# A change to a kernel

A Trainium2 kernel in raw Bass. Each change is traced through the code before it is run; then its result is given, and at the end why.

## The inputs

From the reference program:

~~~python
kernel_name = 'mk_decoder_preln_d1_seqx_r8_d85b9a'
~~~

The reference program's inputs, by name, type and shape:

~~~text
x: float32 [16, 56, 128]
ctx_1024: float32 [16, 1500, 128]
fside_BxS2_0: float32 [16, 1500]
L0_attn_qkv_w: float32 [384, 128]
L0_attn_qkv_b: float32 [384]
L0_attn_proj_w: float32 [128, 128]
L0_attn_proj_b: float32 [128]
L0_xattn_Wq: float32 [128, 128]
L0_xattn_Wk: float32 [128, 128]
L0_xattn_Wv: float32 [128, 128]
L0_xattn_Wo: float32 [128, 128]
L0_ffn_Wg: float32 [128, 32]
L0_ffn_W1: float32 [32, 128, 64]
L0_ffn_W2: float32 [32, 64, 128]
L0_ffn_W3: float32 [32, 128, 64]
L0_ffn_Ws1: float32 [128, 128]
L0_ffn_Ws2: float32 [128, 128]
L0_ffn_Ws3: float32 [128, 128]
~~~

## The kernel

This version passes the check below. Parts that the changes do not touch are left out, as marked.

~~~python
from contextlib import ExitStack
import numpy as np
import concourse.bass as bass
from concourse import mybir
from concourse.alu_op_type import AluOpType as ALU
F32 = mybir.dt.float32
F16 = mybir.dt.float16
U32 = mybir.dt.uint32
ACT = mybir.ActivationFunctionType
AX = mybir.AxisListType
B, S, D, H = 16, 56, 128, 16
HD = D // H
NKEY, KT = 1500, 12
KP = NKEY // KT
T = B * S
TT = T // 128
G = 4
HG = H // G
BIG = 32768.0
TWO_BIGS = float(np.array([BIG, BIG], np.float16).view(np.float32)[0])
SQ = float(HD) ** 0.5
SCALE = 1.0 / SQ
VW = H * (HD + 1)
NE, TOPK, HE = 32, 4, 64
CAP = 4 * T * TOPK // NE
NP = NE // 2
NW = 4
CH = NKEY // 3
ROUNDS = 6
ND = KT // 2
MAXROW = 127
HI_ROW, LO_ROW = 3, 7
# ... lines 33 to 40 stand in the diff
MISC = ["V0", "V1", "sel", "K0", "tr", "K1", "mt", "K2", "V2"]
SMALL = {2: "sel", 3: "tr", 4: "mt"}
# ... lines 43 to 58 left out
def misc_index(r, c, use):
    i = 3 * r + c if isinstance(r, int) else c
# ... lines 61 to 66 stand in the diff
    return (1, d + 3) if d < 3 else (2, d - 3)
def self_uses(j):
# ... lines 69 to 75 left out
def build(nc, x_d, ctx_d, bias_d, qkv_w, qkv_b, proj_w, proj_b, wq, wk, wv, wo,
          wg, w1, w2, w3, ws1, ws2, ws3, out_d):
    with ExitStack() as stack:
        sb = lambda n, s, d: stack.enter_context(nc.sbuf_tensor(n, s, d))
# ... lines 80 to 87 stand in the diff
        zero = sb("zero", [128, 1, 1], F32)
        ones_h = sb("ones_h", [128, 128], F16)
        before = sb("before", [128, 128], F16)
        pairsel = sb("pairsel", [128, NP, 2, HE], F16)
        expert_no = sb("expert_no", [128, NE], F32)
        wnat = sb("wnat", [128, 8, 128], F32)
# ... lines 94 to 103 stand in the diff
        xn = sb("xn", [128, TT, D], F32)
        stats = sb("stats", [128, TT, 6], F32)
# ... lines 106 to 108 left out
        xt1 = sb("xt1", [128, T], F16)
        xt2 = sb("xt2", [128, T], F16)
# ... lines 111 to 123 stand in the diff
        ch = sb("ch", [128, 2, KT, D], F16)
        ct = [sb(f"ct{n}", [128, 2, KT, 128], F16) for n in range(3)]
        k32 = sb("k32", [128, NKEY], F32)
        k12 = sb("k12", [128, 2, NKEY], F16)
# ... lines 128 to 142 stand in the diff
        heads = sb("heads", [S, 144], F32)
# ... lines 144 to 165 left out
        ps = stack.enter_context(nc.psum_tensor("ps", [128, 8, 512], F32))
# ... lines 167 to 169 left out
        mxb = ps[:, 2:6, :]
# ... lines 171 to 177 stand in the diff
        mask_ok = sem("mask_ok")
        w_loaded = sem("w_loaded")
        b_loaded = sem("b_loaded")
        x_loaded = sem("x_loaded")
        bias_loaded = sem("bias_loaded")
        wt_psum = sem("wt_psum")
        wt1_ok = sem("wt1_ok")
        wt2_ok = sem("wt2_ok")
# ... lines 186 to 188 left out
        xt_psum = sem("xt_psum")
# ... lines 190 to 205 stand in the diff
        mself_ok = sem("mself_ok")
        mselft_psum = sem("mselft_psum")
        mselfr_ok = sem("mselfr_ok")
        mself_row = sem("mself_row")
        st_done = sem("st_done")
# ... lines 211 to 215 left out
        misc_done = sem("misc_done")
        misc_read = sem("misc_read")
# ... lines 218 to 220 left out
        xb_ok = sem("xb_ok")
        x_ok = sem("x_ok")
        bias_step = sem("bias_step")
        brow_ok = sem("brow_ok")
        ctx_loaded = [sem(f"ctx_loaded{n}") for n in range(2)]
        ch_ok = [sem(f"ch{part}_ok") for part in (1, 2)]
# ... lines 227 to 231 left out
        mrow_in = [sem(f"mrow_in{n}") for n in range(3)]
# ... lines 233 to 261 left out
        X = ((0, 512), (512, T))
        OUT_TILES = ((0, HALF // 128), (HALF // 128, TT))
        SELF_W, CROSS_W = 0, 4
        def by_group(w):
            return w.rearrange("p (g j e) -> p g j e", g=G, j=HG)
        def by_column(w):
            return w.rearrange("p (j e g) -> p g j e", j=HG, g=G)
        def split_matmul(out, a1, a2, b1, b2):
            nc.tensor.matmul(out, a1, b1, start=True, stop=False)
            nc.tensor.matmul(out, a1, b2, start=False, stop=False)
            return nc.tensor.matmul(out, a2, b1, start=False, stop=True)
# ... lines 273 to 284 left out
        def scores_before(r, c):
            return B + 2 * KT * (3 * r + c)
# ... lines 287 to 293 stand in the diff
            sp.dma_start(xs[:], x_d.rearrange("b s d -> (b s) d").rearrange("(j p) d -> p j d", p=128)
                         ).then_inc(x_loaded, 16)
# ... lines 296 to 310 stand in the diff
                if b >= 2:
                    sp.wait_ge(ch_ok[1], b - 1)
                else:
                    sp.wait_ge(ctx_clear, 1)
                sp.dma_start(ctx[b % 2][0:KP], ctx_d[b].rearrange("(p t) d -> p t d", t=KT)
                             ).then_inc(ctx_loaded[b % 2], 16)
            def transpose_ctx(b):
                if b >= B:
                    return
                if b >= 3:
                    sp.wait_ge(*use_filled(0, b - 3, "V2"))
                for part in range(2):
                    sp.wait_ge(ch_ok[part], b + 1)
                    if part:
                        sp.wait_ge(*turned(0, 0, b))
                    elif b:
# ... lines 327 to 348 stand in the diff
                else:
                    sp.wait_ge(k_ok, 3 * b)
                for row, part in ((0, 0), (1, 1), (2, 0)):
# ... lines 352 to 359 stand in the diff
            sp.wait_ge(big_ok, 1)
# ... lines 361 to 363 left out
            transpose_ctx(1)
# ... lines 365 to 383 stand in the diff
                for k, w in enumerate((a, b_, c_)):
# ... lines 385 to 387 left out
            sp.wait_ge(st_done, scores_before(0, B - 2))
# ... lines 389 to 407 left out
            sp.wait_ge(out_ok, 32)
        @block.gpsimd
        def _(pool):
            steps = [0]
            def step(ins):
                steps[0] += 1
                ins.then_inc(const_step, 1)
                pool.wait_ge(const_step, steps[0])
# ... lines 416 to 431 stand in the diff
            pool.wait_ge(ctx_clear, 1)
# ... lines 433 to 453 left out
            def split_keys(b, j):
                if b >= B:
                    return
                cols = slice(CH * j, CH * j + CH)
# ... lines 458 to 463 left out
                pool.wait_ge(k_step, 3 * (b - 1) + j + 1)
# ... lines 465 to 504 stand in the diff
                last = select(out=pairsel[:], in_=pairsel[:], compare_op=ALU.not_equal, fill=1.0, base=-row0,
                              pattern=[[-2, NP], [-1, 2], [0, HE]], channel_multiplier=1)
# ... lines 507 to 545 left out
        def _(pe):
# ... lines 547 to 559 left out
            def project(weight, half, bank, done):
                cols = slice(HALF * half, HALF * half + HALF)
                split_matmul(ps[:, bank, 0:HALF], wt1[:, weight], wt2[:, weight],
                             xt1[:, cols], xt2[:, cols]).then_inc(done, 1)
# ... lines 564 to 596 left out
            for half in range(2):
# ... lines 598 to 643 stand in the diff
                    mm(obank[32 * quad:32 * quad + 27, 0:168], vt[0:keys, 27 * quad:27 * quad + 27],
                       pt[0:keys, 168 * quad:168 * quad + 168], start=first, stop=last_, skip_group_check=True)
                for quad in range(4):
                    done = mm(obank[32 * quad:32 * quad + 9, 168:224], vt[0:keys, 108 + 9 * quad:117 + 9 * quad],
                              pt[0:keys, 672 + S * quad:672 + S * quad + S], start=False, stop=last_,
                              skip_group_check=True)
                done.then_inc(pv_done, 1)
            def pick_heads():
# ... lines 652 to 654 left out
                last.then_inc(misc_done, 1)
            def self_step(r, c):
                j, k = 2 * r + c, c % 2
                if self_live(r, c):
                    tokens = bass.ds(S * j, S)
                    if not (isinstance(r, int) and j < 2):
# ... lines 661 to 668 stand in the diff
                        pe.wait_ge(vself_ok, j - 1)
                    mm(mbank[k][0:S, 0:D], xt1[:, tokens], wt1[:, SELF_W + 2], start=True, stop=False)
# ... lines 671 to 673 left out
                if self_live(r, c - 3):
                    pe.wait_ge(misc_read, self_index(r, c, "tr"))
                    tr(misc[:, 0:128], tok[:], ident[:]).then_inc(misc_done, 1)
# ... lines 677 to 710 left out
            def max_round(r, c, off, k):
                b, n = 3 * r + c + off, (c + off) % 3
                part, cols = k // 2, slice(CH * (k // 2), CH * (k // 2) + CH)
# ... lines 714 to 716 left out
                for j in range(HG):
                    if j % 2 == 0 and not (isinstance(r, int) and b == 0 and k == 0):
# ... lines 719 to 727 stand in the diff
            def pv_tile(r, c, t):
                pe.wait_ge(exp_done, scores_before(r, c) + 2 * t + 2)
                if t == 0:
                    pe.wait_ge(misc_read, uses_before(r, c))
                    pe.wait_ge(o_read, B + 3 * r + c)
                times_v(v[c % 3][:, t], p[t % 4], KP, t == 0, t == KT - 1)
            def scores(r, c, s, halves=(0, 1)):
                if s == 0:
                    pe.wait_ge(mrow_in[c % 3], 16 * (r + c // 3 + 1))
                for half in halves:
                    pe.wait_ge(exp_done, scores_before(r, c) + 2 * s + half - 1)
# ... lines 739 to 745 stand in the diff
                if not used(r, c, use):
# ... lines 747 to 752 left out
                pe.wait_ge(misc_read, misc_index(r, c, use))
# ... lines 754 to 759 left out
            def small_use(r, c, use):
                if not used(r, c, use):
                    return
                pe.wait_ge(misc_read, misc_index(r, c, use))
# ... lines 764 to 766 left out
                elif use == "tr":
                    pe.wait_ge(tok_ok, 3 * r + c + 1)
# ... lines 769 to 775 stand in the diff
                        small_use(r, c, SMALL[d])
# ... lines 777 to 867 left out
            for half, (a, z) in enumerate(OUT_TILES):
                pe.wait_ge(yt_ok, half + 1)
                for j in range(a, z):
                    last = tr(ps[:, half, 128 * (j - a):128 * (j - a) + 128], yt[:, 128 * j:128 * j + 128], ident[:])
                last.then_inc(yt_psum, 1)
# ... lines 873 to 890 stand in the diff
                if n == 2:
                    A(xt32[:, a:z], ps[:, bank, 0:z - a], ACT.Copy)
# ... lines 893 to 924 stand in the diff
                if early(r, c):
                    A(k12[:, 0, cols], use_bank(r, c, f"K{j}")[:, 0:CH], ACT.Copy).then_inc(k1_ok, 1)
# ... lines 927 to 929 left out
                A(k32[:, cols], misc[:, 0:CH], ACT.Copy).then_inc(misc_read, 1)
            def take_values(r, c, j):
                act.wait_ge(*use_filled(r, c, f"V{j}"))
                A(v[c % 3][0:KP, 4 * j:4 * j + 4, :].rearrange("p t (h e) -> p t h e", h=H)[:, :, :, 0:HD],
                  use_bank(r, c, f"V{j}")[0:KP, :].rearrange("p (t h e) -> p t h e", t=4, h=H), ACT.Copy
                  ).then_inc(use_read(r, c, "V0")[0], 1)
            take = {"K": take_keys, "V": take_values}
# ... lines 937 to 944 stand in the diff
                take[use[0]](0, 0, int(use[1]))
            def self_step(r, c):
                j, k = 2 * r + c, c % 2
                if self_live(r, c):
                    act.wait_ge(st_done, j + 1)
                    if not (isinstance(r, int) and j < 2):
                        act.wait_ge(pv_done, j - 1)
                    A(p[k][0:S].rearrange("p (a c) -> p a c", a=2), sbank[k][0:S, :, 0:448], ACT.Exp,
                      scale=SCALE).then_inc(exp_done, 1)
# ... lines 954 to 963 left out
                if isinstance(r, int) and j == OUT_STEP + 4:
                    act.wait_ge(q_psum, 3)
                    A(q1[:, 0:HALF], ps[:, 5, 0:HALF], ACT.Copy).then_inc(q1_ok, 1)
# ... lines 967 to 970 left out
            for c in (0, 1, 2):
                self_step(0, c)
            for j in range(3, B + 3):
                self_step(j // 2, j % 2)
            for use in ("K0", "K1", "K2"):
                take[use[0]](0, 1, int(use[1]))
            norm_out(1, 1, 1, xt_psum, 4)
            act.wait_ge(pv_done, B)
            def exponential(r, c, s, half):
                tile = B + KT * (3 * r + c) + s
                act.wait_ge(st_done, scores_before(r, c) + 2 * s + half + 1)
# ... lines 982 to 985 left out
            def iteration(r, c):
                i = 3 * r + c
                for d in range(ND):
                    use = SMALL.get(d)
                    if use and used(r, c, use):
                        act.wait_ge(misc_done, misc_index(r, c, use) + 1)
                        if use == "sel":
                            act.wait_ge(tok_ok, 3 * r + c)
                            A(heads[:], misc[0:S, 0:144], ACT.Copy).then_inc(misc_read, 1)
# ... lines 995 to 1001 stand in the diff
                    use = LARGE[d]
# ... lines 1003 to 1054 left out
        def _(dve):
# ... lines 1056 to 1068 left out
            def norm_apply(n, half):
                dve.wait_ge(rstd_ok, 2 * n + half + 1)
                for j in range(*TILES[half]):
                    V.tensor_scalar(xn[:, j], xs[:, j], mv[:, j, 0:1], rstd[:, j:j + 1],
                                    ALU.subtract, ALU.mult).then_inc(xn_ok, 1)
            def norm_out(n, half, bank, done):
                a, z = X[half]
                dve.wait_ge(xt1_ok, 2 * n + half + 1)
# ... lines 1077 to 1164 stand in the diff
                dve.wait_ge(norm_step, batches + 1)
                V.tensor_tensor(tok[0:S, 0:96].rearrange("p (a k e) -> p k a e", a=4, k=3), part[:, 0:3, :, 0:HD],
                                rec[:, 0:3, :].rearrange("p k (a o) -> p k a o", o=1).to_broadcast([S, 3, 4, HD]),
                                ALU.mult)
                V.tensor_tensor(tok[0:S, 96:128].rearrange("p (a e) -> p a e", a=4), part[:, 3, :, 0:HD],
                                rec[:, 3, :].rearrange("p (a o) -> p a o", o=1).to_broadcast([S, 4, HD]),
                                ALU.mult).then_inc(done, 1)
            def self_step(r, c):
                j, k = 2 * r + c, c % 2
                if self_live(r, c):
# ... lines 1175 to 1177 left out
                    V.tensor_tensor(v[2][0:S, k].rearrange("p (h e) -> p h e", h=H)[:, :, 0:HD],
                                    mbank[k][0:S, 0:D].rearrange("p (h e) -> p h e", h=H),
                                    bv[:].rearrange("p (h e) -> p h e", h=H), ALU.add).then_inc(vself_ok, 1)
# ... lines 1181 to 1186 stand in the diff
                    add_to_x(TILES[0], misc, misc_read)
                    dve.wait_ge(misc_read, self_index(r, c, "out") + 1)
# ... lines 1189 to 1210 left out
            def step(ins):
                steps[0] += 1
                ins.then_inc(rt_step, 1)
                dve.wait_ge(rt_step, steps[0])
# ... lines 1215 to 1351 left out
def kernel(**inputs):
# ... lines 1353 to 1358 left out
    for name in _INS:
        a = _np.ascontiguousarray(inputs[name])
        arrays[f"in_{name}"] = a
        args.append(nc.dram_tensor(f"in_{name}", a.shape, _mybir.dt.from_np(a.dtype), kind="ExternalInput").ap())
    out = nc.dram_tensor("out", (B, S, D), _mybir.dt.float32, kind="ExternalOutput").ap()
    (x, ctx, bias, qkv_w, qkv_b, proj_w, proj_b, wq, wk, wv, wo, wg, w1, w2, w3, ws1, ws2, ws3) = args
# ... lines 1365 to 1367 left out
~~~

## The check

Each version is built for the chip and then run in the instruction-level simulator with its race detector on. The run must end, and the outputs must be finite and agree with the reference within bounds. A version can fail by a data race, a semaphore race, a deadlock, NaN or inf, wrong values, a read of memory that it has not written, or a refusal by the build. The simulator fills memory that was never written with NaN and refuses most reads of bytes that still belong to an earlier tile. The race detector takes semaphore waits and drains, with what follows from them, as order. Queue order serves between TensorE's matmuls and transposes, except in the row-tile case below; on another engine it does not order a compute instruction's write after an earlier compute instruction's read, whatever the distance. It also counts as data races, when nothing orders them, two engines on one PSUM bank and 32-partition quadrant, reads included; two matmuls from different row tiles of one tiling mode into one bank and quadrant; and two Pool instructions in which different Q7 cores both read or both write the same 16 partitions, the cores being counted from each operand's start partition. A wait on an engine's compute instruction covers its earlier compute instructions. Most reads of SBUF or PSUM bytes last written under another tensor's name are refused, padding included.

## Change 1, to the kernel above

~~~diff
--- before.py
+++ after.py
@@ -33,8 +33,7 @@
 EPS = 1e-5
 HALF = T // 2
 NFIRST, NREST = 4, 4 * (G - 1)
-PARTS = [((0, 4), (4, B)), ((0, 4), (4, B // 2), (B // 2, B))]
-SELF_ROWS = 97
+PARTS = [((0, B // 2), (B // 2, B)), ((0, 4), (4, B // 2), (B // 2, B))]
 EARLY = 1
 OUT_STEP = 13
 PREP = ["K0", "K1", "K2", "V0", "V1", "V2"]
@@ -61,6 +60,8 @@
     return uses_before(r, c) + [u for u in MISC if used(0, i, u)].index(use)
 def batch_index(r, c, use):
     return misc_index(r, c - OFFSET[use[0]], use)
+def part_of(b):
+    return [a <= b < z for a, z in PARTS[1]].index(True)
 def early(r, c):
     return isinstance(r, int) and 3 * r + c < EARLY
 def round_of(d):
@@ -80,8 +81,6 @@
         sem = lambda n: stack.enter_context(nc.semaphore(n))
         ident = sb("ident", [128, 128], F32)
         identh = sb("identh", [128, 128], F16)
-        grp = sb("grp", [128, G, HG], F32)
-        headmask = sb("headmask", [128, HG], F32)
         blockmask = sb("blockmask", [128, G], F32)
         pick = sb("pick", [128, 3, 4, 9], F32)
         mhalf = sb("mhalf", [128, TT], F32)
@@ -94,10 +93,8 @@
         wt32 = sb("wt32", [128, 2, 128], F32)
         wt1 = sb("wt1", [128, 8, 128], F16)
         wt2 = sb("wt2", [128, 8, 128], F16)
-        wk3 = sb("wk3", [128, 2, G, 3, 32], F16)
         wg_sb = sb("wg_sb", [128, NE], F32)
         bq = sb("bq", [128, 2], F32)
-        bk = sb("bk", [96, G], F32)
         bv = sb("bv", [S, D], F32)
         bp = sb("bp", [128, D], F32)
         xs = sb("xs", [128, TT, D], F32)
@@ -111,13 +108,14 @@
         q1 = sb("q1", [128, T], F16)
         q2 = sb("q2", [128, T], F16)
         attn = sb("attn", [128, T], F32)
-        qs_rows = sb("qs", [128, B, H, S], F16)
-        qs = qs_rows[0:SELF_ROWS]
+        qall = sb("qall", [128, G, B, HG, S], F16)
+        qconst = sb("qconst", [32, HG * G * S], F16)
+        row_fill = sb("row_fill", [128, 2], F32)
+        row_sum = sb("row_sum", [128, 9], F32)
         late = sb("late", [128, 2, T], F32)
         qd = [late[:].rearrange("p a t -> p (a t)").bitcast(F16).rearrange("p (b h q) -> p b h q", b=B, h=HG),
               sb("qd2", [128, B, HG, S], F16)[:]]
         xt32, yt = late[:, 0], late[:, 1]
-        qsb = [sb(f"qsb{n}", [128, H, S], F16) for n in range(3)]
         ks = [sb(f"ks{n}", [128, G, NKEY], F16) for n in range(3)]
         kself = ks[2][:, :, 0:T]
         ctx = [sb(f"ctx{n}", [128, KT, D], F32) for n in range(2)]
@@ -128,15 +126,18 @@
         v = [sb(f"v{n}", [128, KT, VW], F32) for n in range(3)]
         braw = k32[0:48]
         brow = sb("brow", [48, NKEY], F16)
+        braw_rows = braw.rearrange("b (p t) -> b t p", t=KT)
+        brow_rows = brow[:].rearrange("b (t p) -> b t p", t=KT)
+        bias_lo = brow_rows[32:48]
         p = [sb(f"p{n}", [128, H * S], F32) for n in range(2)]
         p.append(wnat[:].rearrange("p n d -> p (n d)")[:, 0:H * S])
-        p.append(qs_rows[:].rearrange("p b h q -> p (b h q)").bitcast(F32)[:, 0:H * S])
+        p.append(sb("p3", [128, H * S], F32))
         mx = sb("mx", [120, 8, 3], F32)
         mcol = sb("mcol", [120, H], F32)
         fold = sb("fold", [120, S], F32)
-        mrow = sb("mrow", [H, S], F16)
-        mself = sb("mself", [112, B, 8], F32)
-        mrow_self = sb("mrow_self", [128, 112], F16)
+        mrow = sb("mrow", [G, HG * S], F16)
+        mself = sb("mself", [120, 2, B, HG], F32)
+        mrow_self = sb("mrow_self", [128, 2 * S], F16)
         osb = sb("osb", [128, 224], F32)
         rec = sb("rec", [S, 4, 4], F32)
         tok = sb("tok", [128, D], F32)
@@ -171,7 +172,11 @@
         misc = ps[:, 6, :]
         obank = ps[:, 7, :]
         ident_ok = sem("ident_ok")
-        grp_ok = sem("grp_ok")
+        row_sum_ok = sem("row_sum_ok")
+        row_fill_ok = sem("row_fill_ok")
+        qconst_ok = sem("qconst_ok")
+        kfill_ok = sem("kfill_ok")
+        qfill_ok = sem("qfill_ok")
         const_ok = sem("const_ok")
         big_ok = sem("big_ok")
         const_step = sem("const_step")
@@ -190,16 +195,15 @@
         xt1_ok = sem("xt1_ok")
         xt2_ok = sem("xt2_ok")
         q_psum = sem("q_psum")
-        bk_psum = sem("bk_psum")
         k_psum = sem("k_psum")
         q1_ok = sem("q1_ok")
         q2_ok = sem("q2_ok")
-        bk_ok = sem("bk_ok")
-        ks1_ok = sem("ks1_ok")
-        ks2_ok = sem("ks2_ok")
+        kself1_ok = sem("kself1_ok")
+        kself2_ok = sem("kself2_ok")
+        kself_in = sem("kself_in")
         qd_ok = [sem(f"qd_ok{n}") for n in range(3)]
         qs_ok = [sem(f"qs_ok{n}") for n in range(2)]
-        qsb_ok = [sem(f"qsb_ok{n}") for n in range(3)]
+        qx_ok = [sem(f"qx_ok{n}") for n in range(3)]
         vself_psum = sem("vself_psum")
         vself_ok = sem("vself_ok")
         mself_psum = sem("mself_psum")
@@ -287,7 +291,8 @@
         def keys_in(r, c):
             return ks_ok[c % 3], 5 * 16 * (r + c // 3 + 1)
         def queries_in(r, c):
-            return qsb_ok[c % 3], 3 * 16 * (r + c // 3 + 1)
+            k = part_of(3 * r + c)
+            return qx_ok[k], 3 * 16
         block = stack.enter_context(nc.Block())
         @block.sync
         def _(sp):
@@ -296,15 +301,18 @@
             sp.dma_start(wnat[:, 0:3, :], qkv_w.rearrange("(n p) d -> p n d", n=3)).then_inc(w_loaded, 16)
             for n, w in enumerate((proj_w, wq, wk, wv, wo)):
                 sp.dma_start(wnat[:, 3 + n, :], w).then_inc(w_loaded, 16)
-            qb = qkv_b.rearrange("(n p a) -> n p a", n=3, a=1)
+            qb = qkv_b.rearrange("(n g j e a) -> n j e g a", n=3, g=G, j=HG, a=1)
             for n in range(2):
-                sp.dma_start(bq[:, n:n + 1], qb[n]).then_inc(b_loaded, 16)
+                sp.dma_start(bq[:, n:n + 1], qb[n], allow_slow_non_contiguous=True).then_inc(b_loaded, 16)
             row = lambda a: a.rearrange("(o n) -> o n", o=1)
             sp.dma_start(bv[:], row(qkv_b[256:384]).to_broadcast([S, D])).then_inc(b_loaded, 16)
             sp.dma_start(bp[:], row(proj_b).to_broadcast([128, D])).then_inc(b_loaded, 16)
             sp.dma_start(wg_sb[:], wg).then_inc(b_loaded, 16)
             for n in range(3):
                 sp.dma_start(braw[16 * n:16 * n + 16], bias_d).then_inc(bias_loaded, 16)
+            sp.wait_ge(qconst_ok, 1)
+            sp.dma_start(qall[3::4].rearrange("p g b h q -> p (g b h q)").rearrange("p (n x) -> p n x", n=B),
+                         qconst[:].rearrange("p (n x) -> p n x", n=1).to_broadcast([32, B, H * S])).then_inc(qfill_ok, 16)
             def load_ctx(b):
                 if b >= B:
                     return
@@ -327,22 +335,25 @@
                         sp.wait_ge(*turned(1, 0, b - 1))
                     sp.dma_start_transpose(out=ct[b % 3][:, part], in_=ch[:, part].rearrange("p t d -> p (t d)")
                                            ).then_inc(ct_ok[part][b % 3], 16)
-            def query_stacks(k):
-                a, z = PARTS[0][k]
-                sp.wait_ge(qd_ok[k], 5)
-                for g in range(G):
-                    for row0, part in ((0, 0), (32, 0), (64, 1)):
-                        sp.dma_start(qs[row0:row0 + 32, a:z, HG * g:HG * g + HG, :],
-                                     qd[part][32 * g:32 * g + 32, a:z]).then_inc(qs_ok[k], 16)
+            def query_rows(n, k, done):
+                a, z = PARTS[n][k]
+                sp.wait_ge(qd_ok[k], 10 if n and k < 2 else 5)
+                for row, part in ((0, 0), (1, 0), (2, 1)):
+                    sp.dma_start(qall[row::4, :, a:z].rearrange("p g b h q -> p g (b h q)"),
+                                 qd[part][:, a:z].rearrange("p b h q -> p (b h q)")).then_inc(done, 16)
+            def self_keys(half):
+                cols = slice(HALF * half, HALF * half + HALF)
+                sp.wait_ge(kself2_ok, half + 1)
+                sp.wait_ge(kfill_ok, 1)
+                for row, part in ((0, 0), (1, 1), (2, 0)):
+                    sp.dma_start(ks[2][row::4, :, cols], k12[:, part, cols]).then_inc(kself_in, 16)
+            def cross_queries(k):
+                sp.wait_ge(st_done, PARTS[1][k][1])
+                query_rows(1, k, qx_ok[k])
             def bias_rows(b):
                 for row, row0 in ((HI_ROW, 0), (LO_ROW, 32)):
                     sp.dma_start(ks[b % 3][row::32], brow[row0 + b:row0 + b + 1].rearrange("o (n k) -> o n k", n=1)
                                  .to_broadcast([1, HG * G, NKEY])).then_inc(ks_ok[b % 3], 16)
-            def load_queries(b):
-                k = 0 if b < 4 else 1 if b < B // 2 else 2
-                sp.wait_ge(qd_ok[k], 10 if k < 2 else 5)
-                for row, part in ((0, 0), (1, 0), (2, 1)):
-                    sp.dma_start(qsb[b % 3][row::4], qd[part][:, b]).then_inc(qsb_ok[b % 3], 16)
             def key_stacks(b):
                 if b < EARLY:
                     sp.wait_ge(*use_read(0, b, "K2"))
@@ -352,8 +363,9 @@
                     sp.dma_start(ks[b % 3][row::4], k12[:, part]).then_inc(ks_ok[b % 3], 16)
             load_ctx(0)
             load_ctx(1)
-            query_stacks(0)
-            query_stacks(1)
+            for half in range(2):
+                query_rows(0, half, qs_ok[half])
+                self_keys(half)
             transpose_ctx(0)
             load_ctx(2)
             sp.wait_ge(brow_ok, 1)
@@ -365,19 +377,20 @@
             load_ctx(3)
             transpose_ctx(2)
             load_ctx(4)
-            load_queries(0)
+            cross_queries(0)
             key_stacks(1)
-            load_queries(1)
+            cross_queries(1)
             transpose_ctx(3)
             load_ctx(5)
             for i in range(B):
                 if i + 2 < B:
                     sp.wait_ge(st_done, scores_before(0, i))
                     key_stacks(i + 2)
-                    load_queries(i + 2)
                     bias_rows(i + 2)
+                if i == 1:
+                    cross_queries(2)
+                load_ctx(i + 6)
                 transpose_ctx(i + 4)
-                load_ctx(i + 6)
                 if i == B - 2:
                     break
             def load_experts(n, a, b_, c_):
@@ -416,16 +429,18 @@
             memset, select = nc.gpsimd.memset, nc.gpsimd.affine_select
             memset(mhalf[:], -0.5)
             memset(zero[:], 0.0)
-            memset(grp[:], 1.0)
+            memset(blockmask[:], 1.0)
+            memset(pick[:], 0.0)
             step(memset(ident[:], 0.0))
             step(select(out=ident[:], in_=ident[:], compare_op=ALU.not_equal, fill=1.0, base=0,
                         pattern=[[-1, 128]], channel_multiplier=1))
             nc.gpsimd.tensor_copy(identh[:], ident[:]).then_inc(ident_ok, 1)
-            step(select(out=grp[:], in_=grp[:], compare_op=ALU.is_ge, fill=0.0, base=0,
-                        pattern=[[-32, G], [-HD, HG]], channel_multiplier=1))
-            select(out=grp[:], in_=grp[:], compare_op=ALU.is_ge, fill=0.0, base=HD - 1,
-                   pattern=[[32, G], [HD, HG]], channel_multiplier=-1).then_inc(grp_ok, 1)
-            pool.wait_ge(grp_ok, 1)
+            step(select(out=blockmask[:], in_=blockmask[:], compare_op=ALU.is_ge, fill=0.0, base=0,
+                        pattern=[[-32, G]], channel_multiplier=1))
+            select(out=blockmask[:], in_=blockmask[:], compare_op=ALU.is_ge, fill=0.0, base=31,
+                   pattern=[[32, G]], channel_multiplier=-1).then_inc(mask_ok, 1)
+            step(select(out=pick[:], in_=pick[:], compare_op=ALU.not_equal, fill=1.0, base=0,
+                        pattern=[[-9, 3], [-32, 4], [-1, 9]], channel_multiplier=1))
             for n in range(2):
                 last = memset(ctx[n][96:128], 0.0)
             last.then_inc(ctx_clear, 1)
@@ -465,40 +480,26 @@
                 nc.gpsimd.tensor_tensor(k12[:, 1, cols], k32[:, cols], k12[:, 0, cols], ALU.subtract).then_inc(k_ok, 1)
             def send_maxima(i):
                 pool.wait_ge(misc_read, misc_index(0, i, "mt") + 1)
-                pool.dma_start(qsb[(i + 1) % 3][MAXROW:MAXROW + 1], mrow[:]).then_inc(mrow_in[(i + 1) % 3], 16)
+                pool.dma_start(qall[MAXROW:MAXROW + 1, :, i + 1].rearrange("o g h q -> o g (h q)"), mrow[:]).then_inc(mrow_in[(i + 1) % 3], 16)
             rstd_of(0, 0)
             rstd_of(0, 1)
             pool.wait_ge(rstd_ok, 2)
-            memset(ks[2][0:96, :, T:NKEY], BIG)
-            step(memset(ks[2][96:128].rearrange("p g k -> p (g k)").bitcast(F32), TWO_BIGS))
+            pool.wait_ge(qd_ok[1], 1)
             split_first(0)
             split_second(0)
-            pool.wait_ge(ch_ok[1], 1)
-            for n in range(2):
-                memset(ks[n][:].rearrange("p g k -> p (g k)").bitcast(F32), TWO_BIGS)
-            for n in range(3):
-                step(memset(qsb[n][:], 0.0))
-                for row, fill in ((HI_ROW, BIG), (LO_ROW, 1.0)):
-                    last = select(out=qsb[n][:].rearrange("p (g h) q -> p g h q", g=G),
-                                  in_=qsb[n][:].rearrange("p (g h) q -> p g h q", g=G), compare_op=ALU.not_equal,
-                                  fill=fill, base=-row, pattern=[[0, G], [-32, HG], [0, S]], channel_multiplier=1)
-                    if row == HI_ROW:
-                        step(last)
-            last.then_inc(big_ok, 1)
-            pool.wait_ge(big_ok, 1)
             for n in range(3):
                 last = memset(v[n][:], 1.0)
             last.then_inc(ones_ok, 1)
+            for n in range(2):
+                memset(ks[n][:].rearrange("p g k -> p (g k)").bitcast(F32), TWO_BIGS)
+            memset(ks[2][:, :, T:NKEY], BIG).then_inc(big_ok, 1)
             split_first(1)
             split_second(1)
-            step(memset(pick[:], 0.0))
             memset(ones_h[:], 1.0)
             memset(before[:], 1.0)
-            memset(pairsel[:], 0.0)
+            step(memset(pairsel[:], 0.0))
             nc.gpsimd.iota(expert_no[:], pattern=[[1, NE]], base=0, channel_multiplier=0,
                            allow_small_or_imprecise_dtypes=True)
-            step(select(out=pick[:], in_=pick[:], compare_op=ALU.not_equal, fill=1.0, base=0,
-                        pattern=[[-9, 3], [-32, 4], [-1, 9]], channel_multiplier=1))
             select(out=before[:], in_=before[:], compare_op=ALU.is_gt, fill=0.0, base=0,
                    pattern=[[1, 128]], channel_multiplier=-1)
             for row0 in (0, 32):
@@ -598,46 +599,41 @@
                 transpose_norm(0, half, 2 + half, xt_psum)
             pe.wait_ge(wt2_ok, 2)
             pe.wait_ge(xt2_ok, 2)
+            pe.wait_ge(b_loaded, 5 * 16)
             for half in range(2):
                 project(SELF_W, half, 4 + half, q_psum)
-            pe.wait_ge(b_loaded, 5 * 16)
-            for g in range(G):
-                for k in range(3):
-                    last = mm(ps[32 * k:32 * k + 32, 0, g:g + 1], ident[:, 32 * g:32 * g + 32], bq[:, 1:2],
-                              start=True, stop=True)
-            last.then_inc(bk_psum, 1)
-            for u in range(2 * G):
-                g, cols = u // 2, slice(HALF * (u % 2), HALF * (u % 2) + HALF)
-                if u == 3:
-                    pe.wait_ge(bk_ok, 1)
-                if u >= 4:
-                    pe.wait_ge(ks2_ok, u - 3)
-                k1w, k2w = (wk3[:, n, g].rearrange("p a c -> p (a c)") for n in range(2))
-                split_matmul(ps[0:96, (1, 6, 7, 0)[u % 4], 0:HALF], k1w, k2w, xt1[:, cols], xt2[:, cols]
-                             ).then_inc(k_psum, 1)
-            def self_maxima(r):
+                project(SELF_W + 1, half, 6 + half, k_psum)
+            def self_round(m):
+                r, odd = m // 2, m % 2
+                if m > 1:
+                    pe.wait_ge(mself_ok, m - 1)
                 for k in range(4):
                     b = 4 * r + k
-                    if not (isinstance(r, int) and r == 0):
-                        pe.wait_ge(mself_ok, b - 3)
-                    for pair in range(8):
-                        last = mm(ps[0:112, k, S * pair:S * pair + S],
-                                  qs[0:96, bass.ds(b, 1), 2 * pair:2 * pair + 2, :].rearrange("p o h q -> p (o h q)"),
-                                  kself[0:96, pair // 2, bass.ds(S * b, S)], start=True, stop=True)
-                    last.then_inc(mself_psum, 1)
+                    for j in range(HG):
+                        for upper in range(2):
+                            g = odd + 2 * upper
+                            last = mm(ps[64 * upper:64 * upper + S, 4 * odd + j, S * k:S * k + S],
+                                      qall[32 * j:32 * j + 31, g, b, j], kself[32 * j:32 * j + 31, g, S * b:S * b + S],
+                                      start=True, stop=True)
+                last.then_inc(mself_psum, 1)
             pe.wait_ge(q2_ok, 2)
-            pe.wait_ge(ks2_ok, 8)
-            pe.wait_ge(qs_ok[0], 12 * 16)
-            self_maxima(0)
-            pe.wait_ge(qs_ok[1], 12 * 16)
-            for r in range(1, B // 4):
-                self_maxima(r)
-            pe.wait_ge(mself_ok, B)
-            tr(ps[:, 0, 0:112], mself[:].rearrange("p b k -> p (b k)"), ident[0:112, 0:112]).then_inc(mselft_psum, 1)
+            pe.wait_ge(kself2_ok, 2)
+            pe.wait_ge(qfill_ok, 16)
+            for half in range(2):
+                pe.wait_ge(qs_ok[half], 3 * 16)
+                pe.wait_ge(kself_in, (half + 1) * 3 * 16)
+                for m in range(4 * half, 4 * half + 4):
+                    self_round(m)
+            pe.wait_ge(mself_ok, 8)
+            for upper in range(2):
+                rows = slice(64 * upper, 64 * upper + S)
+                last = mm(ps[:, 0, S * upper:S * upper + S], mself[rows].rearrange("p g b j -> p (g b j)"),
+                          ident[rows, rows], start=True, stop=True)
+            last.then_inc(mselft_psum, 1)
             for use in PREP:
                 prepare[use[0]](0, 0, int(use[1]))
             pe.wait_ge(mselfr_ok, 1)
-            pe.wait_ge(mself_row, 16)
+            pe.wait_ge(mself_row, 2 * 16)
             pe.wait_ge(prep_read["V"], 3)
             def times_v(vt, pt, keys, first, last_):
                 for quad in range(4):
@@ -661,8 +657,7 @@
                         pe.wait_ge(exp_done, j - 1)
                     for g in range(G):
                         last = mm(sbank[k][0:S, g // 2, 224 * (g % 2):224 * (g % 2) + 224],
-                                  kself[0:SELF_ROWS, g, tokens],
-                                  qs[0:SELF_ROWS, bass.ds(j, 1), HG * g:HG * g + HG, :].rearrange("p o h q -> p (o h q)"),
+                                  kself[:, g, tokens], qall[:, g, j].rearrange("p h q -> p (h q)"),
                                   start=True, stop=True)
                     last.then_inc(st_done, 1)
                     if not (isinstance(r, int) and j < 2):
@@ -719,9 +714,7 @@
                         pe.wait_ge(mx_read, 2 * (ROUNDS * b + k) - 1 + j // 2)
                     for upper in range(2):
                         g = k % 2 + 2 * upper
-                        first, width = S * (HG * g + j), S if upper else 64
-                        last = mm(mxb[64 * upper:64 * upper + width, j, 0:CH],
-                                  qsb[n][32 * j:32 * j + 31].rearrange("p h q -> p (h q)")[:, first:first + width],
+                        last = mm(mxb[64 * upper:64 * upper + S, j, 0:CH], qall[32 * j:32 * j + 31, g, b, j],
                                   ks[n][32 * j:32 * j + 31, g, cols], start=True, stop=True)
                     if j % 2:
                         last.then_inc(mx_psum, 1)
@@ -739,7 +732,7 @@
                     for g in (2 * half, 2 * half + 1):
                         last = mm(stb[half][0:KP, 224 * (g % 2):224 * (g % 2) + 224],
                                   ks[c % 3][:, g, KP * s:KP * s + KP],
-                                  qsb[c % 3][:, HG * g:HG * g + HG].rearrange("p h q -> p (h q)"),
+                                  qall[:, g, 3 * r + c].rearrange("p h q -> p (h q)"),
                                   start=True, stop=True)
                     last.then_inc(st_done, 1)
             def large_use(r, c, use, part=None):
@@ -769,7 +762,9 @@
                     tr(misc[:, 0:128], tok[:], ident[:]).then_inc(misc_done, 1)
                 elif use == "mt":
                     pe.wait_ge(mcol_ok, 3 * r + c + 2)
-                    mm(misc[0:H, 0:S], mcol[:], fold[:], start=True, stop=True).then_inc(misc_done, 1)
+                    for j in range(HG):
+                        last = mm(misc[0:G, S * j:S * j + S], mcol[:, j::HG], fold[:], start=True, stop=True)
+                    last.then_inc(misc_done, 1)
             def iteration(r, c):
                 for d in range(ND):
                     if d in SMALL:
@@ -873,18 +868,18 @@
         @block.scalar
         def _(act):
             A = nc.scalar.activation
+            act.wait_ge(ident_ok, 1)
+            act.wait_ge(row_fill_ok, 1)
+            A(qconst[:], zero[0:32].rearrange("p a b -> p (a b)").to_broadcast([32, H * S]), ACT.Identity,
+              bias=row_fill[0:32, 1:2]).then_inc(qconst_ok, 1)
+            A(kself, zero[:].to_broadcast([128, G, T]), ACT.Identity, bias=row_fill[:, 0:1]).then_inc(kfill_ok, 1)
             for half in range(2):
                 act.wait_ge(wt_psum, half + 1)
                 src = ps[:, half, :].rearrange("p (n e) -> p n e", n=4)
-                if half == 0:
-                    A(wk3[:, 0], src[:, SELF_W + 1].rearrange("p (g a c) -> p g a c", g=G, a=1).to_broadcast([128, G, 3, 32]),
-                      ACT.Copy)
+                for n in range(2):
+                    A(by_column(wt1[:, 4 * half + n]), by_group(src[:, n]), ACT.Copy)
                 A(wt32[:, half], src[:, 3], ACT.Copy)
-                plain = slice(2 * half, 4)
-                if half:
-                    for n in range(2):
-                        A(by_column(wt1[:, 4 + n]), by_group(src[:, n]), ACT.Copy)
-                A(wt1[:, 4 * half + plain.start:4 * half + 4], src[:, plain], ACT.Copy).then_inc(wt1_ok, 1)
+                A(wt1[:, 4 * half + 2], src[:, 2], ACT.Copy).then_inc(wt1_ok, 1)
             def norm_out(n, half, bank, done, count):
                 a, z = X[half]
                 act.wait_ge(done, count)
@@ -893,32 +888,28 @@
                 A(xt1[:, a:z], ps[:, bank, 0:z - a], ACT.Copy).then_inc(xt1_ok, 1)
             def second_queries(n, k):
                 a, z = PARTS[n][k]
-                act.wait_ge(q2_ok, 2 * n + (2 if n == 0 or k == 2 else 1))
+                act.wait_ge(q2_ok, (3 + k // 2) if n else k + 1)
                 if n:
                     for m in range(2):
-                        act.wait_ge(qs_ok[m], 12 * 16)
-                mask = blockmask if n else headmask
+                        act.wait_ge(qs_ok[m], 3 * 16)
                 for h in range(HG):
                     A(qd[1][:, a:z, h, :], q2[:].rearrange("p (b q) -> p b q", b=B)[:, a:z], ACT.Copy,
-                      scale=mask[:, h:h + 1]).then_inc(qd_ok[k], 1)
+                      scale=blockmask[:, h:h + 1]).then_inc(qd_ok[k], 1)
             for half in range(2):
                 norm_out(0, half, 2 + half, xt_psum, half + 1)
             act.wait_ge(b_loaded, 5 * 16)
-            for half in range(2):
+            act.wait_ge(mask_ok, 1)
+            for half in range(2):
+                cols = slice(HALF * half, HALF * half + HALF)
                 act.wait_ge(q_psum, half + 1)
-                A(q1[:, HALF * half:HALF * half + HALF], ps[:, 4 + half, 0:HALF], ACT.Identity,
-                  bias=bq[:, 0:1]).then_inc(q1_ok, 1)
-            act.wait_ge(mask_ok, 1)
-            second_queries(0, 0)
-            act.wait_ge(bk_psum, 1)
-            A(bk[:], ps[0:96, 0, 0:G], ACT.Copy).then_inc(bk_ok, 1)
-            act.wait_ge(bk_ok, 1)
-            for u in range(2 * G):
-                g, cols = u // 2, slice(HALF * (u % 2), HALF * (u % 2) + HALF)
-                act.wait_ge(k_psum, u + 1)
-                A(kself[0:96, g, cols], ps[0:96, (1, 6, 7, 0)[u % 4], 0:HALF], ACT.Identity,
-                  bias=bk[:, g:g + 1]).then_inc(ks1_ok, 1)
-            second_queries(0, 1)
+                A(q1[:, cols], ps[:, 4 + half, 0:HALF], ACT.Identity, bias=bq[:, 0:1]).then_inc(q1_ok, 1)
+                act.wait_ge(k_psum, half + 1)
+                A(k12[:, 0, cols], ps[:, 6 + half, 0:HALF], ACT.Identity, bias=bq[:, 1:2]).then_inc(kself1_ok, 1)
+                second_queries(0, half)
+            act.wait_ge(bias_loaded, 3 * 16)
+            A(braw, braw, ACT.Copy, scale=SQ).then_inc(bias_step, 1)
+            act.wait_ge(bias_step, 1)
+            A(brow_rows, braw_rows, ACT.Copy, scale=1.0 / BIG).then_inc(bias_step, 1)
             def take_keys(r, c, j):
                 act.wait_ge(*use_filled(r, c, f"K{j}"))
                 cols = slice(CH * j, CH * j + CH)
@@ -937,8 +928,10 @@
             act.wait_ge(mselft_psum, 1)
             A(mrow_self[:], ps[:, 0, 0:112], ACT.Copy, scale=1.0 / BIG).then_inc(mselfr_ok, 1)
             act.wait_ge(mselfr_ok, 1)
-            act.dma_start(qs[96:97].rearrange("o b (k h) q -> o (b k) (h q)", k=8), mrow_self[:]
-                          ).then_inc(mself_row, 16)
+            act.wait_ge(qfill_ok, 16)
+            for upper in range(2):
+                act.dma_start(qall[MAXROW:MAXROW + 1, 2 * upper:2 * upper + 2].rearrange("o g b h q -> o (g b h q)"),
+                              mrow_self[:, S * upper:S * upper + S]).then_inc(mself_row, 16)
             act.wait_ge(ones_ok, 1)
             act.wait_ge(brow_ok, 1)
             for use in PREP:
@@ -995,7 +988,7 @@
                         if use == "tr":
                             A(attn[:, bass.ds(S * (i - 1), S)], misc[:, 0:S], ACT.Copy).then_inc(misc_read, 1)
                         if use == "mt":
-                            A(mrow[:], misc[0:H, 0:S], ACT.Copy, scale=1.0 / BIG).then_inc(misc_read, 1)
+                            A(mrow[:], misc[0:G, 0:HG * S], ACT.Copy, scale=1.0 / BIG).then_inc(misc_read, 1)
                     if live(r, c):
                         exponential(r, c, 2 * d, 0)
                         exponential(r, c, 2 * d, 1)
@@ -1077,88 +1070,72 @@
                 V.tensor_tensor(xt2[:, a:z], ps[:, bank, 0:z - a], xt1[:, a:z], ALU.subtract).then_inc(done, 1)
             def first_queries(n, k):
                 a, z = PARTS[n][k]
-                dve.wait_ge(q1_ok, 2 * n + (2 if n == 0 or k == 2 else 1))
+                dve.wait_ge(q1_ok, (3 + k // 2) if n else k + 1)
                 if n:
                     for m in range(2):
-                        dve.wait_ge(qs_ok[m], 12 * 16)
+                        dve.wait_ge(qs_ok[m], 3 * 16)
                 shape = [128, z - a, HG, S]
-                mask = blockmask if n else headmask
                 V.tensor_tensor(qd[0][:, a:z],
                                 q1[:].rearrange("p (b o q) -> p b o q", b=B, o=1)[:, a:z].to_broadcast(shape),
-                                mask[:].rearrange("p (a h b) -> p a h b", a=1, b=1).to_broadcast(shape),
+                                blockmask[:].rearrange("p (a h b) -> p a h b", a=1, b=1).to_broadcast(shape),
                                 ALU.mult).then_inc(qd_ok[k], 1)
             def add_to_x(tiles, bank, done):
                 a, z = tiles
                 V.tensor_tensor(xs[:, a:z], xs[:, a:z],
                                 bank[:, 0:128 * (z - a)].rearrange("p (j d) -> p j d", d=D), ALU.add
                                 ).then_inc(done, 1)
+            V.memset(ps[32:64, 2:6, 384:512], 0.0)
+            dve.wait_ge(ident_ok, 1)
+            V.tensor_reduce(row_sum[0:32, 0:8], ident[0:32, 0:32].rearrange("p (j e) -> p e j", j=HG), axis=AX.X, op=ALU.add)
+            V.tensor_reduce(row_sum[:, 8:9], ident[:].rearrange("p (j x) -> p j x", j=HG)[:, :, HI_ROW:LO_ROW + 1:4],
+                            axis=AX.XY, op=ALU.add).then_inc(row_sum_ok, 1)
+            dve.wait_ge(row_sum_ok, 1)
+            V.scalar_tensor_tensor(row_fill[0:32, 1:2], row_sum[0:32, 0:1], BIG, row_sum[0:32, 1:2], ALU.mult, ALU.add)
+            V.tensor_scalar(row_fill[:, 0:1], row_sum[:, 8:9], -BIG, BIG, ALU.mult, ALU.add).then_inc(row_fill_ok, 1)
             dve.wait_ge(x_loaded, 16)
             for half in range(2):
                 norm_stats(0, half)
             for half in range(2):
                 norm_apply(0, half)
-            dve.wait_ge(grp_ok, 1)
-            V.tensor_reduce(blockmask[:], grp[:], axis=AX.X, op=ALU.add)
-            V.tensor_reduce(headmask[:], grp[:].rearrange("p g h -> p h g"), axis=AX.X, op=ALU.add).then_inc(mask_ok, 1)
             for half in range(2):
                 dve.wait_ge(wt1_ok, half + 1)
-                if half == 0:
-                    V.tensor_tensor(wk3[:, 1], ps[:, 0, 128:256].rearrange("p (g a c) -> p g a c", g=G, a=1)
-                                    .to_broadcast([128, G, 3, 32]), wk3[:, 0], ALU.subtract)
-                src, plain = ps[:, half, :].rearrange("p (n e) -> p n e", n=4), slice(2 * half, 4)
-                if half:
-                    for n in range(2):
-                        V.tensor_tensor(by_column(wt2[:, 4 + n]), by_group(src[:, n]), by_column(wt1[:, 4 + n]),
-                                        ALU.subtract)
-                V.tensor_tensor(wt2[:, 4 * half + plain.start:4 * half + 4], src[:, plain],
-                                wt1[:, 4 * half + plain.start:4 * half + 4], ALU.subtract).then_inc(wt2_ok, 1)
+                src = ps[:, half, :].rearrange("p (n e) -> p n e", n=4)
+                for n in range(2):
+                    V.tensor_tensor(by_column(wt2[:, 4 * half + n]), by_group(src[:, n]), by_column(wt1[:, 4 * half + n]),
+                                    ALU.subtract)
+                V.tensor_tensor(wt2[:, 4 * half + 2], src[:, 2], wt1[:, 4 * half + 2], ALU.subtract).then_inc(wt2_ok, 1)
             for half in range(2):
                 norm_out(0, half, 2 + half, xt2_ok)
-            dve.wait_ge(bias_loaded, 3 * 16)
-            V.tensor_scalar(braw, braw, SQ, None, ALU.mult).then_inc(bias_step, 1)
-            dve.wait_ge(bias_step, 1)
-            by_tile = braw.rearrange("b (p t) -> b t p", t=KT)
-            rows = brow[:].rearrange("b (t p) -> b t p", t=KT)
-            V.tensor_scalar(rows, by_tile, 1.0 / BIG, None, ALU.mult).then_inc(bias_step, 1)
-            dve.wait_ge(bias_step, 2)
-            V.scalar_tensor_tensor(rows[32:48], rows[32:48], -BIG, by_tile[32:48], ALU.mult, ALU.add).then_inc(brow_ok, 1)
             dve.wait_ge(b_loaded, 5 * 16)
+            dve.wait_ge(mask_ok, 1)
             for half in range(2):
                 cols = slice(HALF * half, HALF * half + HALF)
                 dve.wait_ge(q1_ok, half + 1)
                 V.scalar_tensor_tensor(q2[:, cols], ps[:, 4 + half, 0:HALF], bq[:, 0:1], q1[:, cols],
                                        ALU.add, ALU.subtract).then_inc(q2_ok, 1)
-            dve.wait_ge(mask_ok, 1)
-            first_queries(0, 0)
-            for u in range(2 * G):
-                g, cols = u // 2, slice(HALF * (u % 2), HALF * (u % 2) + HALF)
-                dve.wait_ge(ks1_ok, u + 1)
-                V.scalar_tensor_tensor(kself[32:64, g, cols], ps[32:64, (1, 6, 7, 0)[u % 4], 0:HALF], bk[32:64, g:g + 1],
-                                       kself[32:64, g, cols], ALU.add, ALU.subtract).then_inc(ks2_ok, 1)
-            first_queries(0, 1)
+                first_queries(0, half)
+                dve.wait_ge(kself1_ok, half + 1)
+                V.scalar_tensor_tensor(k12[:, 1, cols], ps[:, 6 + half, 0:HALF], bq[:, 1:2], k12[:, 0, cols],
+                                       ALU.add, ALU.subtract).then_inc(kself2_ok, 1)
             def take_keys(j):
                 dve.wait_ge(k1_ok, j + 1)
                 V.tensor_tensor(k12[:, 1, CH * j:CH * j + CH], use_bank(0, 0, f"K{j}")[:, 0:CH],
                                 k12[:, 0, CH * j:CH * j + CH], ALU.subtract).then_inc(prep_read["K"], 1)
-            def self_maxima(r):
-                for k in range(4):
-                    b = 4 * r + k
-                    dve.wait_ge(mself_psum, b + 1)
-                    V.tensor_reduce(mself[:, bass.ds(b, 1), :].rearrange("p o k -> p (o k)"),
-                                    ps[0:112, k, 0:8 * S].rearrange("p (k s) -> p k s", k=8),
-                                    axis=AX.X, op=ALU.max, negate=True).then_inc(mself_ok, 1)
+            def self_round(m):
+                r, odd = m // 2, m % 2
+                dve.wait_ge(mself_psum, m + 1)
+                V.tensor_reduce(mself[:, odd, 4 * r:4 * r + 4].rearrange("p b j -> p j b"),
+                                ps[0:120, 4 * odd:4 * odd + 4, 0:4 * S].rearrange("p j (b s) -> p j b s", b=4),
+                                axis=AX.X, op=ALU.max, negate=True).then_inc(mself_ok, 1)
             for n in range(2):
                 V.memset(p[n][:], 0.0)
             V.memset(mcol[:], 0.0)
             V.memset(tok[:], 0.0).then_inc(tok_ok, 1)
             V.tensor_tensor(fold[:], ident[0:120, 0:S], ident[0:120, 64:120], ALU.add).then_inc(clear_ok, 1)
-            self_maxima(0)
-            for r in range(1, B // 4):
-                self_maxima(r)
+            for m in range(8):
+                self_round(m)
             for j in range(3):
                 take_keys(j)
-            V.tensor_tensor(xs[:], xs[:], bp[:].rearrange("p (o d) -> p o d", o=1).to_broadcast([128, TT, D]),
-                            ALU.add).then_inc(xb_ok, 1)
             def normalize(batches, src, done):
                 part = src[0:S, 0:144].rearrange("p (k a e) -> p k a e", k=4, a=4)
                 V.reciprocal(rec[:], part[:, :, :, HD]).then_inc(norm_step, 1)
@@ -1181,6 +1158,12 @@
                 if self_live(r, c - 2):
                     dve.wait_ge(misc_done, self_index(r, c, "sel") + 1)
                     normalize(j - 2, misc, misc_read)
+                if j == 4:
+                    dve.wait_ge(bias_step, 2)
+                    V.scalar_tensor_tensor(bias_lo, bias_lo, -BIG, braw_rows[32:48], ALU.mult, ALU.add).then_inc(brow_ok, 1)
+                if j == 8:
+                    V.tensor_tensor(xs[:], xs[:], bp[:].rearrange("p (o d) -> p o d", o=1).to_broadcast([128, TT, D]),
+                                    ALU.add).then_inc(xb_ok, 1)
                 if isinstance(r, int) and j == OUT_STEP:
                     dve.wait_ge(xb_ok, 1)
                     dve.wait_ge(misc_done, self_index(r, c, "out") + 1)
~~~

### Trace

1. Hunks in order.
- PARTS[0] becomes (0,8),(8,16). SELF_ROWS, grp, headmask, wk3, bk, the 97-row qs and qsb go.
- New buffers: qall, qconst, row_fill, row_sum, p3. mself and mrow change shape.
- New semaphores: row_sum_ok, row_fill_ok, qconst_ok, kfill_ok, qfill_ok, kself1_ok, kself2_ok, kself_in, qx_ok.
- Sync: permuted bq load, the qfill broadcast, query_rows, self_keys, cross_queries.
- Pool: masks built from blockmask, pick moved up, a new wait on qd_ok[1], memsets moved, maxima sent into qall row 127.
- PE: the self K projection goes to banks 6 and 7, self_round uses banks 0-7, the mself transpose becomes two matmuls into bank 0, and mt becomes four matmuls.
- ACT: constant fills, k12 high part, bias scaling. DVE: PSUM memset, row sums, k12 low part, self_round, later bias_lo and xs+bp.

2. Constants. `row_sum[0:32, 0:8]` holds 1 where p%8 equals e. `row_fill[0:32, 1:2]` is then 32768 at p%8=0, 1 at p%8=1, else 0. Through `qall[3::4]` partition p lands on row 3+4p, so rows 3, 35, 67, 99 get BIG and 7, 39, 71, 103 get 1. Row 127 is p=31, value 0. `row_fill[:, 0:1]` is 0 on rows 3 and 7 of each 32 and BIG elsewhere. All values fit fp16. DVE waits `row_sum_ok` before using the sums, and ACT waits `row_fill_ok`; its `zero` operand comes from Pool before `ident_ok`, which ACT also waits on.

3. Layout. Column order (j e g) puts source partition 32j+4e+g at `qall[row::4]` partition 32j+4e+row, group g. The destination is [32,4,n], the source [128,n]: equal counts in the same order. qfill has 16 repeats of 896 = G·HG·S. The bq rearrangement "n j e g a" agrees with the permuted columns.

4. Unwritten PSUM. The self reduction reads `ps[0:120, 4*odd:4*odd+4, 0:4*S]`, including rows 56-63 that no round writes. Does NaN enter? Banks 0 and 1 held 128-row weight transposes, 2 and 3 the x transposes, 4-7 projections of 448 columns. Columns 0:224 are all finite. The cross rounds reach column 500; `V.memset(ps[32:64, 2:6, 384:512], 0.0)` supplies the tail of bank 3. PE's first writes of banks 2 and 3 follow DVE's normalised x, so the memset is ordered before them.

5. Bank reuse for self_round. m=0 uses banks 0-3 and m=1 uses 4-7; m=2 waits `mself_ok >= 1`. Before m=0, PE waits `q2_ok` 2 and `kself2_ok` 2, after ACT and DVE are done with banks 4-7; `xt2_ok` 2 covers banks 2 and 3. Within a round, row tile j writes only bank 4*odd+j, so row tiles stay in separate banks.

6. Row 127. ACT's DMA follows `qfill_ok`, and PE waits `mself_row` 32, the full count of two DMAs. send_maxima for batch i+1 follows a misc_read that follows a PE mt matmul. Where batch 0's mt stands among the self steps is in left-out lines. cross_queries(0) waits `st_done >= 4`, so self scores 0-3 have read their qall slices.

7. qd counts. Each (n,k) gives one DVE and four ACT increments: qd_ok[0] and qd_ok[1] reach 5, then 10, while qd_ok[2] reaches 5. query_rows waits exactly those totals. Pool's new line is `pool.wait_ge(qd_ok[1], 1)`. Which increment makes the 1? DVE adds its one after `first_queries(0, 1)`; ACT adds four after `q2_ok >= 2`, which DVE raises before first_queries. Nothing orders DVE's multiply against ACT's first copy, so either engine's increment can satisfy this wait. The protected work is only pacing, but the wait is ambiguous.

8. kself_in. Sync runs query_rows(0,0), self_keys(0), query_rows(0,1), self_keys(1). Each self_keys issues three DMAs, +16 each, on the one semaphore. Half 1's DMAs are held by `qd_ok[1] >= 5`, `kself2_ok >= 2` and `kfill_ok`, none of which follows completion of half 0's DMAs. PE waits `kself_in >= 48` for half 0, then reads columns 0:448. Could 48 be met by, say, 40 from half 0 and 8 from half 1? The Trainium skill's DMA page says sixteen engines finish independently and that two in-flight DMAs sharing a semaphore let a threshold pass before the first has landed. Being late is no order: no line makes the half-1 issue wait for PE or for kself_in. The second wait, 96, is the full total and sound. `qs_ok[half]` is split per half; kself_in is not.

9. The mself transpose. `ps[:, 0, S * upper:...]` is written from `mself[rows]` with rows 0:56, then 64:120. K=56 from partition 0 and from partition 64 are 64-row tiles 0 and 64. Both write bank 0 over all four quadrants with no wait between them. The Trainium skill's PSUM page says different row tiles may not write one bank at the same time, and disjoint columns do not help. This is a second fault, of the data-race kind. It comes after `mself_ok >= 8`, so later than steps 7 and 8.

10. Remaining places. The mt matmuls use K=120 from partition 0 every time, one row tile. ACT's in-place `A(braw, ...)` is followed by a wait on bias_step 1. DVE's bias_lo waits bias_step 2 at j=4, and sync waits brow_ok before bias rows. The loads moved after transpose_ctx(i+4) keep their own waits; their full closure depends on lines left out.

11. Weighing. The values look right, and no deadlock appears in the printed lines. Three ordering faults stand: qd_ok[1] at 1 (two engines), kself_in at 48 (two batches of DMAs), and the two row tiles in bank 0. The first two are ambiguous waits independent of the schedule and are met before the third. The forecast is a semaphore race, with the bank-0 row-tile conflict as the alternative first report.

Verdict before the run: it fails with a semaphore race (chance of passing: 8 in 100).

### Result

The version failed with a semaphore race.

~~~text
SemaphoreRace: Pool (I-456) waits for semaphore $131 qd_ok1 >= 1, which can be met by DVE (I-9017) (incremented it to 1) and also by Activation (I-7231) (incremented it to 2), Activation (I-7232) (incremented it to 3), Activation (I-7233) (incremented it to 4), Activation (I-7234) (incremented it to 5): on hardware the wait may pass after either.
~~~

## Trying a fix

Step 7 names it: Pool I-456 waits `qd_ok[1]` at 1, met by DVE I-9017 or Activation I-7231 to I-7234. All five must be counted. Steps 8 and 9 hold too, and are mended. ACT's `brow_ok` wait before PREP also precedes DVE's step 4: a cycle, so `bias_lo` moves.

~~~diff
--- before.py
+++ after.py
@@ -201,5 +201,5 @@
         kself1_ok = sem("kself1_ok")
         kself2_ok = sem("kself2_ok")
-        kself_in = sem("kself_in")
+        kself_in = [sem(f"kself_in{n}") for n in range(2)]
         qd_ok = [sem(f"qd_ok{n}") for n in range(3)]
         qs_ok = [sem(f"qs_ok{n}") for n in range(2)]
@@ -347,5 +347,5 @@
                 sp.wait_ge(kfill_ok, 1)
                 for row, part in ((0, 0), (1, 1), (2, 0)):
-                    sp.dma_start(ks[2][row::4, :, cols], k12[:, part, cols]).then_inc(kself_in, 16)
+                    sp.dma_start(ks[2][row::4, :, cols], k12[:, part, cols]).then_inc(kself_in[half], 16)
             def cross_queries(k):
                 sp.wait_ge(st_done, PARTS[1][k][1])
@@ -485,5 +485,5 @@
             rstd_of(0, 1)
             pool.wait_ge(rstd_ok, 2)
-            pool.wait_ge(qd_ok[1], 1)
+            pool.wait_ge(qd_ok[1], 5)
             split_first(0)
             split_second(0)
@@ -622,5 +622,5 @@
             for half in range(2):
                 pe.wait_ge(qs_ok[half], 3 * 16)
-                pe.wait_ge(kself_in, (half + 1) * 3 * 16)
+                pe.wait_ge(kself_in[half], 3 * 16)
                 for m in range(4 * half, 4 * half + 4):
                     self_round(m)
@@ -628,6 +628,6 @@
             for upper in range(2):
                 rows = slice(64 * upper, 64 * upper + S)
-                last = mm(ps[:, 0, S * upper:S * upper + S], mself[rows].rearrange("p g b j -> p (g b j)"),
-                          ident[rows, rows], start=True, stop=True)
+                last = mm(ps[:, 0, S * upper:S * upper + S], mself[:].rearrange("p g b j -> p (g b j)"),
+                          ident[0:120, rows], start=True, stop=True)
             last.then_inc(mselft_psum, 1)
             for use in PREP:
@@ -1135,4 +1135,6 @@
             for m in range(8):
                 self_round(m)
+            dve.wait_ge(bias_step, 2)
+            V.scalar_tensor_tensor(bias_lo, bias_lo, -BIG, braw_rows[32:48], ALU.mult, ALU.add).then_inc(brow_ok, 1)
             for j in range(3):
                 take_keys(j)
@@ -1159,7 +1161,4 @@
                     dve.wait_ge(misc_done, self_index(r, c, "sel") + 1)
                     normalize(j - 2, misc, misc_read)
-                if j == 4:
-                    dve.wait_ge(bias_step, 2)
-                    V.scalar_tensor_tensor(bias_lo, bias_lo, -BIG, braw_rows[32:48], ALU.mult, ALU.add).then_inc(brow_ok, 1)
                 if j == 8:
                     V.tensor_tensor(xs[:], xs[:], bp[:].rearrange("p (o d) -> p o d", o=1).to_broadcast([128, TT, D]),
~~~

Count 5 takes every first-part increment; the next five follow the `qs_ok` waits. Each half of `kself_in` now has its full total of 48. Both maxima matmuls use K=120, one row tile; rows 56-63 are finite and meet zeros of `ident`. `bias_lo` needs only ACT's scaling, issued before ACT's `brow_ok` wait, so that cycle is gone. One semaphore more should fit. Orders in left-out lines are the remaining risk. Chance of passing: 72 in 100.

The patched version gave wrong values.

~~~text
output 0 (16, 56, 128): relative error 3.713e-01 (under 2e-2 is asked for); farthest at (15, 50, 78): 3.3295860290527344 for 0.2884884476661682
~~~

### A second try, on top of the first

The first fault is gone and the run ends; a wrong value that it hid now shows: relative error 3.713e-01 against 2e-2, farthest at (15, 50, 78). The removed Pool `select` used `[-32, HG]`, so head h got `BIG` only at row 3+32h and 1 only at 7+32h. The new `qconst` has one bias per partition, the same for every head, so `qall` holds `BIG` at rows 3, 35, 67, 99 for all heads. `bias_rows` fills all four row groups of `ks`, and `scores` contracts 128 rows: the bias counts four times. Max rounds contract one head's 31 rows and count it once. Step 2 listed these rows but missed the head. A repair can make the fill depend on head: `row_fill` column 1+h is `BIG` at p=8h, 1 at p=8h+1.

~~~diff
--- before.py
+++ after.py
@@ -111,5 +111,5 @@
         qall = sb("qall", [128, G, B, HG, S], F16)
         qconst = sb("qconst", [32, HG * G * S], F16)
-        row_fill = sb("row_fill", [128, 2], F32)
+        row_fill = sb("row_fill", [128, 1 + HG], F32)
         row_sum = sb("row_sum", [128, 9], F32)
         late = sb("late", [128, 2, T], F32)
@@ -311,5 +311,5 @@
             for n in range(3):
                 sp.dma_start(braw[16 * n:16 * n + 16], bias_d).then_inc(bias_loaded, 16)
-            sp.wait_ge(qconst_ok, 1)
+            sp.wait_ge(qconst_ok, HG)
             sp.dma_start(qall[3::4].rearrange("p g b h q -> p (g b h q)").rearrange("p (n x) -> p n x", n=B),
                          qconst[:].rearrange("p (n x) -> p n x", n=1).to_broadcast([32, B, H * S])).then_inc(qfill_ok, 16)
@@ -871,6 +871,8 @@
             act.wait_ge(ident_ok, 1)
             act.wait_ge(row_fill_ok, 1)
-            A(qconst[:], zero[0:32].rearrange("p a b -> p (a b)").to_broadcast([32, H * S]), ACT.Identity,
-              bias=row_fill[0:32, 1:2]).then_inc(qconst_ok, 1)
+            for h in range(HG):
+                A(qconst[:].rearrange("p (b h q) -> p b h q", b=G, h=HG)[:, :, h, :],
+                  zero[0:32].to_broadcast([32, G, S]), ACT.Identity,
+                  bias=row_fill[0:32, 1 + h:2 + h]).then_inc(qconst_ok, 1)
             A(kself, zero[:].to_broadcast([128, G, T]), ACT.Identity, bias=row_fill[:, 0:1]).then_inc(kfill_ok, 1)
             for half in range(2):
@@ -1087,9 +1089,8 @@
             V.memset(ps[32:64, 2:6, 384:512], 0.0)
             dve.wait_ge(ident_ok, 1)
-            V.tensor_reduce(row_sum[0:32, 0:8], ident[0:32, 0:32].rearrange("p (j e) -> p e j", j=HG), axis=AX.X, op=ALU.add)
             V.tensor_reduce(row_sum[:, 8:9], ident[:].rearrange("p (j x) -> p j x", j=HG)[:, :, HI_ROW:LO_ROW + 1:4],
                             axis=AX.XY, op=ALU.add).then_inc(row_sum_ok, 1)
             dve.wait_ge(row_sum_ok, 1)
-            V.scalar_tensor_tensor(row_fill[0:32, 1:2], row_sum[0:32, 0:1], BIG, row_sum[0:32, 1:2], ALU.mult, ALU.add)
+            V.scalar_tensor_tensor(row_fill[0:32, 1:1 + HG], ident[0:32, 0:32:8], BIG, ident[0:32, 1:32:8], ALU.mult, ALU.add)
             V.tensor_scalar(row_fill[:, 0:1], row_sum[:, 8:9], -BIG, BIG, ALU.mult, ALU.add).then_inc(row_fill_ok, 1)
             dve.wait_ge(x_loaded, 16)
~~~

Each 896-element repeat is four batches of 224 in h, q order, and 16 repeats tile g, b, h, q, so the head pattern stays aligned. `scores` then counts the bias once, as the max rounds do. Row 127 starts at zero as before. The four copies each raise `qconst_ok`, and sync waits for all four. `row_fill` grows by 12 bytes per partition. A further wrong value in left-out lines is the main risk; the projection and maxima layouts agree on recount. Chance of passing: 88 in 100.

The patched version passed the check.

The pass confirms the per-head fill: first try wrong values, second none. It isolates neither the `kself_in` split, the K=120 maxima nor the `bias_lo` move, and was not run on a chip. Count 5 cures the named race, though "All five must be counted" holds only on `qd_ok[1]`: Pool could wait for `kself2_ok` at 2. Given up is the deferral of `bias_lo` to step 4. `row_sum` columns 0 to 7 now stand unused.

## Why change 1 failed

The deciding rule is the message's own: a wait must not be satisfiable by different unordered increments. Before the change Pool had no wait on `qd_ok[1]` here, and sync waited for the full 5. Increments 6 to 10 are harmless to a wait for 5, being ordered after the ones it counts.

The first try's run showed a second fault, in the values. A matmul sums over all the partitions it is given. With the bias in all four row groups of `ks`, a fill row that is zero for each head outside its own block, as the removed `select` made it, counts the bias once when `scores` contracts 128 rows.

Whether a chip would be harmed by the wait at 1 is unclear. Either increment follows `q2_ok` reaching 2, and no printed Pool access after the wait needs one particular producer, so it is likely only pacing. The bodies of `split_first` and `split_second` are left out, however.

The trace in hindsight. Step 7 decided it. Its "only pacing" rests on left-out split bodies.

Step 11 is false twice. "no deadlock appears": ACT waits `brow_ok` before PREP, DVE's `take_keys(0)` needs ACT's later `k1_ok`, and DVE raises `brow_ok` only at j == 4. That cycle is certain from the printed lines (not run); the patched version raises `brow_ok` before `take_keys(0)`. "The values look right": the first try's run came out wrong, and the per-head fill alone, added in the second, made it pass.

Step 10 has the move backwards: the diff puts `load_ctx(i + 6)` before `transpose_ctx(i + 4)`, where it had stood after it. The message does not turn on this.

Steps 8 and 9 name faults that no message settles. The patched version has neither: it splits `kself_in` by half and gives both matmuls into bank 0 the same 120 rows, so one row tile.

To carry over. When a wait uses a semaphore raised by several engines or DMAs, check that each increment it does not count is ordered after the wait or after the increments that it counts. When a producer moves later, follow its older waits for a cycle. When a fill is rebuilt, check it per head as well as per row.
